# A change to a kernel

A Trainium2 kernel in Tile for eight cores. Each change is traced through the code before it is run; then its result is given, and at the end why.

## The inputs

From the reference program:

~~~python
kernel_name = 'mk_decoder_preln_d1_seqx_r2_84d666'
~~~

The reference program's inputs, by name, type and shape, before any split over the cores:

~~~text
x: bfloat16 [16, 100, 512]
ctx_1024: bfloat16 [16, 722, 512]
L0_attn_WQ: bfloat16 [512, 2048]
L0_attn_bQ: bfloat16 [2048]
L0_attn_WK: bfloat16 [512, 512]
L0_attn_bK: bfloat16 [512]
L0_attn_WV: bfloat16 [512, 2048]
L0_attn_bV: bfloat16 [2048]
L0_attn_WO: bfloat16 [512, 512]
L0_attn_bO: bfloat16 [512]
L0_attn_sink_scalars: bfloat16 [64]
L0_attn_v_nulls: bfloat16 [64, 32]
L0_xattn_Wq: bfloat16 [512, 512]
L0_xattn_bq: bfloat16 [512]
L0_xattn_Wk: bfloat16 [512, 512]
L0_xattn_bk: bfloat16 [512]
L0_xattn_Wv: bfloat16 [512, 512]
L0_xattn_bv: bfloat16 [512]
L0_xattn_Wo: bfloat16 [512, 512]
L0_xattn_bo: bfloat16 [512]
L0_ffn_w_freq_real: bfloat16 [512, 512]
L0_ffn_w_freq_imag: bfloat16 [512, 512]
L0_ffn_bias: bfloat16 [512]
~~~

## The kernel

This version passes the check below.

~~~python
import numpy as np
import ml_dtypes
import concourse.bass as bass
from concourse import mybir
F32 = mybir.dt.float32
BF = mybir.dt.bfloat16
ALU = mybir.AluOpType
ACTF = mybir.ActivationFunctionType
AX = mybir.AxisListType
T = 100
KV = 722
HK = 361
NB = 2
BIG = float(2**40)
NEG = -30000.0
SCALE = float(1.0 / np.sqrt(np.float32(32.0)))
def input_shard_spec():
    ax = ("core_a", "core_b", "hbm")
    return {"x": (ax, None, None), "ctx_1024": (ax, None, None)}
def _tables():
    bf = ml_dtypes.bfloat16
    t = {}
    p = np.arange(128)
    rm = np.zeros((128, 128), np.float32)
    for i in range(64):
        rm[2 * i + 1, 2 * i] = -1.0
        rm[2 * i, 2 * i + 1] = 1.0
    bones = (p[:, None] // 32 == p[None, :] // 32).astype(np.float32)
    d = p % 32
    inv = 1.0 / 10000.0 ** (2.0 * (d // 2) / 32.0)
    ang = np.arange(T)[None, :] * inv[:, None]
    eye = np.eye(128, dtype=np.float32)
    t["pa"] = np.concatenate([eye, -eye, rm, bones, np.cos(ang), np.sin(ang)], 1).astype(np.float32).astype(bf)
    q = np.arange(T)[:, None]
    k = np.arange(T)[None, :]
    dist = q - k
    masks = np.stack([(dist >= g) & (dist < h) for h, g in [(16, 0), (128, 16), (128, 0)]], 0)
    mb = np.where(masks, 0.0, NEG)
    zb = np.where((~masks).any(-1), 0.0, NEG)
    t["pb"] = np.concatenate(
        [
            mb.transpose(1, 0, 2).reshape(T, 300),
            mb.transpose(2, 0, 1).reshape(T, 300),
            (~masks).astype(np.float32).transpose(2, 0, 1).reshape(T, 300),
            np.repeat(zb.T[:, :, None], 16, 2).reshape(T, 48),
        ],
        1,
    ).astype(np.float32).astype(bf)
    sel = np.zeros((128, 6, T), np.float32)
    for r, row in enumerate((0, 1, 2, 3, 4, 32)):
        sel[row, r, :] = 4.0 if r == 3 else 1.0
    t["sel"] = sel.astype(bf)
    ne = np.zeros((65, 48, 101), np.float32)
    for h in range(48):
        ne[h, h, :] = -1.0
    t["negE"] = ne.astype(bf)
    n = np.arange(512)
    w = 2 * np.pi * ((n[:, None] * n[None, :]) % 512) / 512.0
    t["dftc"] = np.cos(w).astype(np.float32).astype(bf)
    t["dfts"] = np.sin(w).astype(np.float32).astype(bf)
    return t
def kernel(tc, ins, outs):
    nc = tc.nc
    out = outs[0]
    dram = {k: nc.inline_tensor(v, name="tb_" + k) for k, v in _tables().items()}
    with (
        tc.sbuf_pool(name="const", bufs=1) as cp,
        tc.sbuf_pool(name="work", bufs=2) as wp,
        tc.sbuf_pool(name="topk", bufs=3) as kp,
        tc.psum_pool(name="ps", bufs=1) as pp,
    ):
        def b1(shape, dtype=F32, name="b1"):
            full = pp.tile([128, 512] if dtype == F32 else [128, 1024], dtype, name=name, tag="b1", bufs=4)
            n = int(np.prod(shape[1:]))
            v = full[0 : shape[0], 0:n]
            if len(shape) == 3:
                v = v.rearrange("p (a b) -> p a b", a=shape[1])
            elif len(shape) == 4:
                v = v.rearrange("p (a b c) -> p a b c", a=shape[1], b=shape[2])
            return v
        def b2(name, tag):
            return pp.tile([128, 2, 512], F32, name=name, tag=tag, bufs=1)
        nc.scalar.preload_act_table_set("natural_log_exp_and_others")
        x_sb = cp.tile([T, NB, 512], BF, name="x_sb")
        nc.sync.dma_start(out=x_sb[:], in_=ins["x"][:, :, :].rearrange("b t c -> t b c"))
        def load_const(k, eng):
            a = dram[k]
            tl = cp.tile(list(a.shape), BF, name="c_" + k)
            eng.dma_start(out=tl[:], in_=a[:])
            return tl
        pa = load_const("pa", nc.sync)
        ident, nident, rot, bones = (pa[:, i * 128 : (i + 1) * 128] for i in range(4))
        cosT = pa[:, 512 : 512 + T]
        sinT = pa[:, 512 + T : 512 + 2 * T]
        rowt = cp.tile([40, 128], BF, name="rowt")
        def rows(r0, name, n0, n1):
            nr = (n1 - n0) // 128
            nc.scalar.dma_start(
                out=rowt[r0 : r0 + nr, :], in_=ins[name][n0:n1].rearrange("(r p) -> r p", p=128)
            )
        rows(0, "L0_attn_bQ", 0, 1536)
        rows(12, "L0_attn_bK", 0, 512)
        rows(16, "L0_xattn_bq", 0, 512)
        rows(20, "L0_xattn_bk", 0, 512)
        rows(24, "L0_xattn_bv", 0, 512)
        rows(28, "L0_attn_bV", 1536, 2048)
        nc.scalar.dma_start(
            out=rowt[32:36, :],
            in_=ins["L0_attn_v_nulls"][48:64, :].rearrange("(r j) d -> r (j d)", j=4),
        )
        nc.scalar.dma_start(
            out=rowt[36:40, :].rearrange("r (j d) -> r j d", d=32),
            in_=ins["L0_attn_sink_scalars"][48:64].rearrange("(r j) -> r j", j=4)[:, :, None].to_broadcast([4, 4, 32]),
        )
        def load_w(name, c0, c1, tag, eng, slot=None):
            tl = cp.tile([128, 4, c1 - c0], BF, name=tag, tag=slot or tag)
            eng.dma_start(out=tl[:], in_=ins[name][:, c0:c1].rearrange("(c p) o -> p c o", p=128))
            return tl
        wk = load_w("L0_attn_WK", 0, 512, "wk", nc.sync)
        wq = [load_w("L0_attn_WQ", i * 512, (i + 1) * 512, f"wq{i}", nc.sync) for i in range(3)]
        pb = load_const("pb", nc.sync)
        maskb = pb[:, 0:300].rearrange("p (a k) -> p a k", a=3)
        maskbT = pb[:, 300:600].rearrange("p (a k) -> p a k", a=3)
        nmaskT = pb[:, 600:900].rearrange("p (a k) -> p a k", a=3)
        zb = pb[:, 900:948]
        sinkrow = cp.tile([65, 48], BF, name="sinkrow")
        nc.gpsimd.dma_start(out=sinkrow[64:65, :], in_=ins["L0_attn_sink_scalars"][0:48][None, :])
        sinkb = cp.tile([T, 48], BF, name="sinkb")
        nc.gpsimd.dma_start(out=sinkb[:], in_=ins["L0_attn_sink_scalars"][0:48].partition_broadcast(T))
        wv = [load_w("L0_attn_WV", i * 512, (i + 1) * 512, f"wv{i}", nc.sync) for i in range(3)]
        negE = load_const("negE", nc.sync)
        brow = cp.tile([128, 512], BF, name="brow")
        nc.gpsimd.memset(brow[:], 0.0)
        nc.gpsimd.dma_start(out=brow[0:3, :], in_=ins["L0_attn_bV"][0:1536].rearrange("(r o) -> r o", r=3))
        nc.gpsimd.dma_start(out=brow[3:4, :], in_=ins["L0_attn_bO"][:][None, :])
        nc.gpsimd.dma_start(out=brow[4:5, :], in_=ins["L0_ffn_bias"][:][None, :])
        sel = load_const("sel", nc.gpsimd)
        ctxT = [cp.tile([128, 4, 736], BF, name=f"ctxT{b}") for b in range(NB)]
        def tload_w(name, tag):
            tl = cp.tile([128, 4, 512], BF, name=tag)
            nc.sync.dma_start_transpose(out=tl[:], in_=ins[name][:, :])
            return tl
        nc.sync.dma_start_transpose(out=ctxT[0][:, :, 0:720], in_=ins["ctx_1024"][0][0:720, :])
        xwkT = tload_w("L0_xattn_Wk", "xwkT")
        wv.append(load_w("L0_attn_WV", 1536, 2048, "wv3", nc.sync))
        wo = load_w("L0_attn_WO", 0, 512, "wo", nc.sync)
        xwqT = tload_w("L0_xattn_Wq", "xwqT")
        xwvT = tload_w("L0_xattn_Wv", "xwvT")
        nc.sync.dma_start_transpose(out=ctxT[1][:, :, 0:720], in_=ins["ctx_1024"][1][0:720, :])
        xwoT = tload_w("L0_xattn_Wo", "xwoT")
        ctail = cp.tile([2, NB, 512], BF, name="ctail")
        nc.gpsimd.dma_start(out=ctail[:], in_=ins["ctx_1024"][:, 720:722, :].rearrange("b k c -> k b c"))
        xbo = cp.tile([33, 512], BF, name="xbo")
        nc.gpsimd.dma_start(out=xbo[32:33, :], in_=ins["L0_xattn_bo"][:][None, :])
        va = [cp.tile([101, 48, 33], BF, name=f"va{b}") for b in range(NB)]
        for b in range(NB):
            nc.gpsimd.memset(va[b][:, :, 32:33], 1.0)
            nc.gpsimd.dma_start(
                out=va[b][100:101, :, 0:32], in_=ins["L0_attn_v_nulls"][0:48, :][None, :, :]
            )
        pcol = cp.tile([128, 40], F32, name="pcol")
        pt = b1([128, 40], BF, "pcol_ps")
        nc.tensor.transpose(pt, rowt[:], ident[0:40, 0:40])
        nc.vector.tensor_copy(out=pcol[:], in_=pt)
        def do_tanh(dst, src, tmp):
            nc.scalar.activation(out=tmp, in_=src, func=ACTF.Exp, scale=2.0)
            nc.vector.tensor_scalar(out=tmp, in0=tmp, scalar1=1.0, scalar2=None, op0=ALU.add)
            nc.vector.reciprocal(tmp, tmp)
            nc.vector.tensor_scalar(out=dst, in0=tmp, scalar1=-2.0, scalar2=1.0, op0=ALU.mult, op1=ALU.add)
        th1 = cp.tile([T, 48], F32, name="th1")
        zt = cp.tile([T, 48], F32, name="zt")
        do_tanh(zt[:], sinkb[:], th1[:])
        nc.vector.tensor_tensor(out=zt[:], in0=zt[:], in1=zb, op=ALU.max)
        th2 = cp.tile([65, 48], F32, name="th2")
        do_tanh(negE[64:65, :, 100], sinkrow[64:65, :], th2[64:65, :])
        ts3 = cp.tile([128, 4], F32, name="ts3")
        th3 = cp.tile([128, 4], F32, name="th3")
        do_tanh(ts3[:], pcol[:, 36:40], th3[:])
        mx3 = cp.tile([128, 4], F32, name="mx3")
        nc.vector.tensor_scalar(out=mx3[:], in0=ts3[:], scalar1=0.0, scalar2=None, op0=ALU.max)
        c3a = cp.tile([128, 4], F32, name="c3a")
        nc.scalar.activation(out=c3a[:], in_=mx3[:], func=ACTF.Exp, scale=-1.0)
        c3b = cp.tile([128, 4], F32, name="c3b")
        nc.vector.tensor_sub(c3b[:], ts3[:], mx3[:])
        nc.scalar.activation(out=c3b[:], in_=c3b[:], func=ACTF.Exp)
        z3 = cp.tile([128, 4], F32, name="z3")
        nc.vector.scalar_tensor_tensor(out=z3[:], in0=c3a[:], scalar=float(T), in1=c3b[:], op0=ALU.mult, op1=ALU.add)
        nc.vector.reciprocal(z3[:], z3[:])
        nc.vector.tensor_mul(c3a[:], c3a[:], z3[:])
        nc.vector.tensor_mul(c3b[:], c3b[:], z3[:])
        o3c = cp.tile([128, 4], F32, name="o3c")
        nc.vector.scalar_tensor_tensor(out=o3c[:], in0=pcol[:, 28:32], scalar=float(T), in1=c3a[:], op0=ALU.mult, op1=ALU.mult)
        nc.vector.tensor_mul(c3b[:], c3b[:], pcol[:, 32:36])
        nc.vector.tensor_add(o3c[:], o3c[:], c3b[:])
        def layernorm(src, dst, nm):
            st = wp.tile([T, 6], F32, name="st" + nm, tag="lnst")
            mv = wp.tile([T, 2], F32, name="mv" + nm, tag="lnmv")
            rs = wp.tile([T, 1], F32, name="rs" + nm, tag="lnrs")
            nc.vector.bn_stats(out=st[:], in_=src)
            nc.vector.bn_aggr(out=mv[:], in_=st[:])
            nc.vector.tensor_scalar(out=rs[:], in0=mv[:, 1:2], scalar1=1e-5, scalar2=None, op0=ALU.add)
            nc.scalar.activation(out=rs[:], in_=rs[:], func=ACTF.Ln)
            nc.scalar.activation(out=rs[:], in_=rs[:], func=ACTF.Exp, scale=-0.5)
            nc.vector.tensor_scalar(
                out=dst, in0=src, scalar1=mv[:, 0:1], scalar2=rs[:, 0:1], op0=ALU.subtract, op1=ALU.mult
            )
        def transpose4(src, dst, nm):
            ps = b1([128, 4, T], BF, "tp" + nm)
            for c in range(4):
                nc.tensor.transpose(ps[:, c, :], src[:, c * 128 : (c + 1) * 128], ident[0:T, 0:T])
            nc.vector.tensor_copy(out=dst, in_=ps)
        xT = cp.tile([128, 4, NB * T], BF, name="xT")
        for b in range(NB):
            xn = wp.tile([T, 512], BF, name="xn", tag="xn")
            layernorm(x_sb[:, b, :], xn[:], f"a{b}")
            transpose4(xn, xT[:, :, b * T : (b + 1) * T], f"a{b}")
        qh = cp.tile([128, 12, NB * T], BF, name="qh")
        kz = [cp.tile([128, 4, NB * T], BF, name=f"kz{j}") for j in range(4)]
        for j in range(4):
            nc.gpsimd.memset(kz[j][:], 0.0)
        def qk_proj(w, col0, bias0):
            ps = b1([128, 2, NB * T], F32, "qkps")
            for u in range(2):
                for c in range(4):
                    nc.tensor.matmul(
                        ps[:, u, :], lhsT=w[:, c, col0 + u * 128 : col0 + (u + 1) * 128], rhs=xT[:, c, :],
                        start=(c == 0), stop=(c == 3),
                    )
            a = wp.tile([128, 2, NB * T], BF, name="qka", tag="qka", bufs=3)
            for u in range(2):
                nc.scalar.activation(
                    out=a[:, u, :], in_=ps[:, u, :], func=ACTF.Identity, bias=pcol[:, bias0 + u : bias0 + u + 1]
                )
            af = a[:].rearrange("p u t -> p (u t)")
            sq = wp.tile([128, 2 * NB * T], BF, name="qksq", tag="qksq", bufs=3)
            nc.gpsimd.tensor_tensor(out=sq[:], in0=af, in1=af, op=ALU.mult)
            return a, sq
        def qk_rope(a, sq, is_k, dst0, tag):
            W4 = 2 * NB * T
            af = a[:].rearrange("p u t -> p (u t)")
            sr = b2("ssrt", tag)
            ss = sr[:, 0, 0:W4]
            rt = sr[:, 1, 0:W4]
            nc.tensor.matmul(rt, lhsT=rot, rhs=af, start=True, stop=True)
            nc.tensor.matmul(ss, lhsT=bones, rhs=sq[:], start=True, stop=True)
            rs = wp.tile([128, W4], F32, name="qkrs", tag="qkrs", bufs=2)
            if is_k:
                nc.scalar.activation(out=rs[:], in_=ss, func=ACTF.Ln)
            else:
                nc.scalar.activation(out=rs[:], in_=ss, func=ACTF.Ln, scale=1.0 / 32.0, bias=epsq[:, 0:1])
            rsb = wp.tile([128, W4], BF, name="qkrsb", tag="qkrsb", bufs=2)
            nc.scalar.activation(out=rsb[:], in_=rs[:], func=ACTF.Exp, scale=-0.5)
            c4 = cosT[:, None, :].to_broadcast([128, 4, T])
            s4 = sinT[:, None, :].to_broadcast([128, 4, T])
            t1 = wp.tile([128, 4, T], BF, name="qkt1", tag="qkt1", bufs=2)
            nc.vector.tensor_tensor(out=t1[:], in0=af.rearrange("p (a t) -> p a t", t=T), in1=c4, op=ALU.mult)
            t2 = wp.tile([128, 4, T], BF, name="qkt2", tag="qkt2", bufs=2)
            nc.vector.tensor_tensor(out=t2[:], in0=rt.rearrange("p (a t) -> p a t", t=T), in1=s4, op=ALU.mult)
            nc.vector.tensor_tensor(out=t1[:], in0=t1[:], in1=t2[:], op=ALU.add)
            t1f = t1[:].rearrange("p a t -> p (a t)")
            if is_k:
                for j in range(4):
                    nc.vector.tensor_tensor(
                        out=kz[j][32 * j : 32 * j + 32, dst0 : dst0 + 2, :].rearrange("p u t -> p (u t)"),
                        in0=t1f[32 * j : 32 * j + 32, :], in1=rsb[32 * j : 32 * j + 32, :], op=ALU.mult,
                    )
            else:
                nc.vector.tensor_tensor(
                    out=qh[:, dst0 : dst0 + 2, :].rearrange("p u t -> p (u t)"), in0=t1f, in1=rsb[:], op=ALU.mult
                )
        epsq = cp.tile([128, 1], F32, name="epsq")
        nc.vector.memset(epsq[:], float(np.finfo(np.float32).eps))
        units = [(wk, u * 256, 12 + 2 * u, True, 2 * u) for u in range(2)]
        units += [(wq[u // 2], (u % 2) * 256, 2 * u, False, 2 * u) for u in range(6)]
        prev = None
        for n, (w_, c_, b_, isk, d_) in enumerate(units):
            cur = qk_proj(w_, c_, b_)
            if prev is not None:
                qk_rope(*prev)
            prev = (*cur, isk, d_, ("s1", "s2")[n % 2])
        qk_rope(*prev)
        def values(b):
            for br in range(3):
                ps = b1([T, 512], F32, "vps")
                for c in range(4):
                    nc.tensor.matmul(ps, lhsT=xT[:, c, b * T : (b + 1) * T], rhs=wv[br][:, c, :], start=(c == 0), stop=False)
                nc.tensor.matmul(ps, lhsT=sel[:, br, :], rhs=brow[:], start=False, stop=True)
                nc.scalar.copy(
                    out=va[b][0:T, br * 16 : (br + 1) * 16, 0:32], in_=ps.rearrange("p (h d) -> p h d", d=32)
                )
                yield
        o3 = cp.tile([128, 4, NB], F32, name="o3")
        def branch3():
            xs = cp.tile([128, 4, NB], BF, name="xs")
            xsf = cp.tile([128, 4, NB], F32, name="xsf")
            nc.vector.tensor_reduce(
                out=xsf[:], in_=xT[:].rearrange("p c (b t) -> p c b t", b=NB), axis=AX.X, op=ALU.add
            )
            nc.vector.tensor_copy(out=xs[:], in_=xsf[:])
            ps = b1([128, 4, NB], F32, "v3ps")
            for g in range(4):
                for c in range(4):
                    nc.tensor.matmul(
                        ps[:, g, :], lhsT=wv[3][:, c, g * 128 : (g + 1) * 128], rhs=xs[:, c, :], start=(c == 0), stop=(c == 3)
                    )
            nc.vector.tensor_tensor(out=o3[:], in0=ps, in1=c3a[:, :, None].to_broadcast([128, 4, NB]), op=ALU.mult)
            nc.vector.tensor_tensor(out=o3[:], in0=o3[:], in1=o3c[:, :, None].to_broadcast([128, 4, NB]), op=ALU.add)
        mxT = [cp.tile([65, T], BF, name=f"mxT{b}") for b in range(NB)]
        for b in range(NB):
            nc.vector.memset(mxT[b][:], 0.0)
            nc.vector.memset(mxT[b][64:65, :], 1.0)
        x1 = [cp.tile([T, 512], F32, name=f"x1_{b}") for b in range(NB)]
        e0t = [None, None]
        def attn_max(b, wide):
            ts = slice(b * T, (b + 1) * T)
            mxa = wp.tile([T, 48], F32, name="mxa", tag="mxa")
            step = 2 if wide else 1
            for un in range(0, 12, step):
                if wide:
                    full = b2("sps", ("s1", "s2")[(un // 2) % 2])
                    pss = [full[0:T, w, 0 : 4 * T].rearrange("p (j t) -> p j t", j=4) for w in range(2)]
                else:
                    pss = [b1([T, 4, T], F32, "sps")]
                for w, ps in enumerate(pss):
                    br, g = (un + w) // 4, (un + w) % 4
                    nc.tensor.matmul(
                        ps, lhsT=ident[0:T, 0:T], rhs=maskb[:, br : br + 1, :].to_broadcast([T, 4, T]),
                        start=True, stop=False,
                    )
                    for j in range(4):
                        nc.tensor.matmul(
                            ps[:, j, :], lhsT=qh[:, un + w, ts], rhs=kz[j][:, g, ts], start=False, stop=(j == 3)
                        )
                if wide:
                    nc.vector.tensor_reduce(
                        out=mxa[:, un * 4 : un * 4 + 8].rearrange("p (w j) -> p w j", w=2),
                        in_=full[0:T, :, 0 : 4 * T].rearrange("p w (j t) -> p w j t", j=4), axis=AX.X, op=ALU.max,
                    )
                else:
                    nc.vector.tensor_reduce(out=mxa[:, un * 4 : un * 4 + 4], in_=pss[0], axis=AX.X, op=ALU.max)
                yield
            mxb = wp.tile([T, 48], BF, name="mxb", tag="mxb")
            nc.vector.tensor_tensor(out=mxb[:], in0=mxa[:], in1=zt[:], op=ALU.max)
            e0 = wp.tile([T, 48], F32, name="e0", tag="e0")
            nc.scalar.activation(out=e0[:], in_=mxb[:], func=ACTF.Exp, scale=-1.0)
            pst = b1([48, T], BF, "mxtps")
            nc.tensor.transpose(pst, mxb[:], ident[0:T, 0:T])
            nc.scalar.copy(out=mxT[b][0:48, :], in_=pst)
            e0t[b] = e0
            yield
        def attn_out(b):
            e0 = e0t[b]
            ts = slice(b * T, (b + 1) * T)
            obs = []
            for br in range(3):
                ob = wp.tile([T, 16, 32], BF, name=f"ob{br}", tag=f"ob{br}", bufs=1)
                obs.append(ob)
                for hf in range(2):
                    h0 = br * 16 + hf * 8
                    pts = []
                    for g in (2 * hf, 2 * hf + 1):
                        un = br * 4 + g
                        ps = b1([101, 4, T], F32, "stps")
                        for j in range(4):
                            nc.tensor.matmul(
                                ps[:, j, :], lhsT=negE[:, un * 4 + j, :], rhs=mxT[b][:], start=(j == 0), stop=False,
                                skip_group_check=True,
                            )
                        nc.tensor.matmul(
                            ps[0:T], lhsT=ident[0:T, 0:T], rhs=maskbT[:, br : br + 1, :].to_broadcast([T, 4, T]),
                            start=False, stop=False, skip_group_check=True,
                        )
                        for j in range(4):
                            nc.tensor.matmul(
                                ps[0:T, j, :], lhsT=kz[j][:, g, ts], rhs=qh[:, un, ts], start=False, stop=(j == 3),
                                skip_group_check=True,
                            )
                        pt_ = wp.tile([101, 4, T], BF, name="pT", tag="pT", bufs=2)
                        nc.scalar.activation(out=pt_[:], in_=ps, func=ACTF.Exp)
                        pts.append(pt_)
                    ups = b1([T, 8, 33], F32, "ups")
                    nc.tensor.matmul(ups, lhsT=nmaskT[:, br, :], rhs=va[b][0:T, h0 : h0 + 8, :], start=True, stop=True)
                    eu = wp.tile([T, 8, 33], BF, name="eu", tag="eu", bufs=2)
                    nc.vector.tensor_tensor(
                        out=eu[:], in0=ups, in1=e0[:, h0 : h0 + 8, None].to_broadcast([T, 8, 33]), op=ALU.mult
                    )
                    ops = b1([T, 8, 33], F32, "ops")
                    nc.tensor.matmul(ops, lhsT=ident[0:T, 0:T], rhs=eu[:], start=True, stop=False)
                    for h in range(8):
                        nc.tensor.matmul(
                            ops[:, h, :], lhsT=pts[h // 4][:, h % 4, :], rhs=va[b][:, h0 + h, :], start=False, stop=(h == 7)
                        )
                    rz = wp.tile([T, 8], F32, name="rz", tag="rz")
                    nc.vector.reciprocal(rz[:], ops[:, :, 32])
                    nc.vector.tensor_tensor(
                        out=ob[:, hf * 8 : hf * 8 + 8, :], in0=ops[:, :, 0:32],
                        in1=rz[:, :, None].to_broadcast([T, 8, 32]), op=ALU.mult,
                    )
                    yield
            ot = b1([128, 4, T], F32, "otps")
            for g in range(4):
                for br in range(3):
                    nc.tensor.matmul(
                        ot[:, g, :], lhsT=obs[br][:].rearrange("p h d -> p (h d)")[:, g * 128 : (g + 1) * 128],
                        rhs=ident[0:T, 0:T], start=(br == 0), stop=(br == 2),
                    )
            oT = wp.tile([128, 4, T], BF, name="oT", tag="oT")
            nc.vector.tensor_tensor(
                out=oT[:], in0=ot, in1=o3[:, :, b : b + 1].to_broadcast([128, 4, T]), op=ALU.add
            )
            ps = b1([T, 512], F32, "wops")
            nc.tensor.matmul(ps, lhsT=sel[:, 3, :], rhs=brow[:], start=True, stop=False)
            for c in range(4):
                nc.tensor.matmul(ps, lhsT=oT[:, c, :], rhs=wo[:, c, :], start=False, stop=(c == 3))
            nc.vector.scalar_tensor_tensor(
                out=x1[b][:], in0=ps, scalar=0.25, in1=x_sb[:, b, :], op0=ALU.mult, op1=ALU.add
            )
            yield
        kT = [cp.tile([128, 4, KV], BF, name=f"kT{b}") for b in range(NB)]
        vx = [cp.tile([128, 6, 512], BF, name=f"vx{b}") for b in range(NB)]
        def ctx_tail(b):
            ps = b1([128, 4, 2], BF, "ctps")
            for c in range(4):
                nc.tensor.transpose(ps[:, c, :], ctail[0:2, b, c * 128 : (c + 1) * 128], ident[0:2, 0:2])
            nc.vector.tensor_copy(out=ctxT[b][:, :, 720:722], in_=ps)
        def ctx_k(b, g, tag):
            ps = b2("kps", tag)
            for hf in range(2):
                for c in range(4):
                    nc.tensor.matmul(
                        ps[:, hf, 0:HK], lhsT=xwkT[:, c, g * 128 : (g + 1) * 128],
                        rhs=ctxT[b][:, c, hf * HK : (hf + 1) * HK], start=(c == 0), stop=(c == 3),
                    )
            nc.scalar.activation(
                out=kT[b][:, g, :].rearrange("p (a k) -> p a k", a=2), in_=ps[:, :, 0:HK], func=ACTF.Identity,
                bias=pcol[:, 20 + g : 21 + g],
            )
        def ctx_v(b, m):
            n = min(128, KV - m * 128)
            ps = b1([n, 512], F32, "xvps")
            for c in range(4):
                nc.tensor.matmul(
                    ps, lhsT=ctxT[b][:, c, m * 128 : m * 128 + n], rhs=xwvT[:, c, :], start=(c == 0), stop=(c == 3)
                )
            nc.scalar.copy(out=vx[b][0:n, m, :], in_=ps)
        qz = [cp.tile([128, 4, 3, 4, 32], BF, name=f"qz{b}") for b in range(NB)]
        qr = cp.tile([128, 8 * 144], BF, name="qr")
        for b in range(NB):
            nc.gpsimd.memset(qz[b][:], 0.0)
        nc.gpsimd.memset(qr[:], 0.0)
        qrv = qr[:].rearrange("p (a n) -> p a n", n=144)
        def xq(b):
            xn = wp.tile([T, 512], BF, name="xn2", tag="xn")
            layernorm(x1[b][:], xn[:], f"b{b}")
            xnT = wp.tile([128, 4, T], BF, name="xnT", tag="xnT")
            transpose4(xn, xnT[:], f"b{b}")
            ps = b1([128, 4, T], F32, "xqps")
            for g in range(4):
                for c in range(4):
                    nc.tensor.matmul(
                        ps[:, g, :], lhsT=xwqT[:, c, g * 128 : (g + 1) * 128], rhs=xnT[:, c, :], start=(c == 0), stop=(c == 3)
                    )
            q = wp.tile([128, 4, T], F32, name="xq", tag="xq", bufs=1)
            nc.vector.tensor_tensor(
                out=q[:], in0=ps, in1=pcol[:, 16:20, None].to_broadcast([128, 4, T]), op=ALU.add
            )
            for j in range(4):
                sl = slice(32 * j, 32 * j + 32)
                nc.scalar.mul(
                    out=qz[b][sl, :, :, j, :], in_=q[sl, :, 0:96].rearrange("p g (i s) -> p g i s", s=32), mul=SCALE
                )
                nc.vector.tensor_scalar(
                    out=qrv[sl, 4 * b : 4 * b + 4, 4 * j : 4 * j + 4], in0=q[sl, :, 96:100], scalar1=SCALE, scalar2=None,
                    op0=ALU.mult,
                )
        es = [cp.tile([128, 768], BF, name=f"es{i}") for i in range(2)]
        for e in es:
            nc.gpsimd.memset(e[:, KV:768], 0.0)
        aoT = [cp.tile([128, 4, T], BF, name=f"aoT{b}") for b in range(NB)]
        cst = cp.tile([128, 2], F32, name="cst")
        nc.vector.memset(cst[:, 0:1], -1.0)
        nc.vector.memset(cst[:, 1:2], BIG)
        H2 = 181
        H3 = HK - H2
        def scores(ps, parts, more):
            for hf in range(2):
                for n, (lhs, kt) in enumerate(parts):
                    nc.tensor.matmul(
                        ps[:, hf, 0:HK], lhsT=lhs, rhs=kt[:, hf * HK : (hf + 1) * HK],
                        start=(n == 0), stop=(n == len(parts) - 1 and not more),
                    )
        def st_scores(t):
            s1 = b2("s1", "s1")
            scores(s1, t["parts"], False)
            s = kp.tile([128, 2, HK], F32, name="s", tag="s", bufs=4)
            nc.scalar.copy(out=s[:], in_=s1[:, :, 0:HK])
            t["s"] = s
        def st_fold(t):
            s = t["s"]
            hi = kp.tile([128, HK], F32, name="hi", tag="hi", bufs=2)
            nc.vector.tensor_tensor(out=hi[:], in0=s[:, 0, :], in1=s[:, 1, :], op=ALU.max)
            lo = kp.tile([128, HK], F32, name="lo", tag="lo", bufs=2)
            nc.gpsimd.tensor_tensor(out=lo[:], in0=s[:, 0, :], in1=hi[:], op=ALU.subtract)
            nc.gpsimd.tensor_tensor(out=lo[:], in0=lo[:], in1=s[:, 1, :], op=ALU.add)
            w = kp.tile([128, H2 + 16], F32, name="w", tag="w", bufs=3)
            nc.vector.tensor_tensor(out=w[:, 0:H3], in0=hi[:, 0:H3], in1=hi[:, H2:HK], op=ALU.max)
            nc.gpsimd.tensor_copy(out=w[:, H3:H2], in_=hi[:, H3:H2])
            lo2 = kp.tile([128, H3], F32, name="lo2", tag="lo2", bufs=2)
            nc.gpsimd.tensor_tensor(out=lo2[:], in0=hi[:, 0:H3], in1=w[:, 0:H3], op=ALU.subtract)
            nc.gpsimd.tensor_tensor(out=lo2[:], in0=lo2[:], in1=hi[:, H2:HK], op=ALU.add)
            t["w"], t["lo"], t["lo2"] = w, lo, lo2
        def st_top(t):
            w = t["w"]
            nc.vector.max(out=w[:, H2 : H2 + 8], in_=t["lo"][:])
            nc.vector.max(out=w[:, H2 + 8 : H2 + 16], in_=t["lo2"][:])
            m8 = kp.tile([128, 32], F32, name="m8", tag="m8", bufs=2)
            v = kp.tile([128, H2 + 16], F32, name="v", tag="v", bufs=1)
            src = w
            for r in range(4):
                nc.vector.max(out=m8[:, 8 * r : 8 * r + 8], in_=src[:])
                if r < 3:
                    nc.vector.match_replace(
                        out=v[:], in_to_replace=m8[:, 8 * r : 8 * r + 8], in_values=src[:], imm_value=-3.0e38
                    )
                    src = v
            bt = kp.tile([128, 4], F32, name="bt", tag="bt", bufs=4)
            nc.vector.tensor_tensor(out=bt[:, 0:2], in0=m8[:, 0:32:31], in1=cst[:], op=ALU.mult)
            nc.gpsimd.tensor_tensor(out=bt[:, 2:3], in0=bt[:, 0:1], in1=m8[:, 31:32], op=ALU.add)
            nc.gpsimd.tensor_scalar(
                out=bt[:, 3:4], in0=bt[:, 2:3], scalar1=BIG * 2.0**-22, scalar2=bt[:, 1:2], op0=ALU.mult, op1=ALU.add
            )
            t["bt"] = bt
        def st_exp(t):
            bt = t["bt"]
            r_ = kp.tile([128, 2, HK], BF, name="r", tag="r", bufs=2)
            nc.scalar.activation(out=r_[:], in_=t["s"][:], func=ACTF.Relu, scale=-BIG, bias=bt[:, 3:4])
            s2 = b2("s2", "s2")
            scores(s2, t["parts"], True)
            for hf in range(2):
                nc.tensor.matmul(s2[:, hf, 0:HK], lhsT=nident, rhs=r_[:, hf, :], start=False, stop=True)
            e = es[t["n"] % 2]
            z = kp.tile([128, 2], F32, name="z", tag="z", bufs=2)
            nc.scalar.activation(
                out=e[:, 0:KV].rearrange("p (a k) -> p a k", a=2), in_=s2[:, :, 0:HK], func=ACTF.Exp, bias=bt[:, 0:1],
                accum_out=z[:, 0:1],
            )
            nc.vector.reciprocal(z[:, 1:2], z[:, 0:1])
            dg = kp.tile([128, 128], BF, name="dg", tag="dg", bufs=2)
            nc.gpsimd.tensor_scalar(out=dg[:], in0=ident, scalar1=z[:, 1:2], scalar2=1.0, op0=ALU.mult, op1=ALU.mult)
            t["e"], t["dg"] = e, dg
        def st_pv(t):
            e, dg = t["e"], t["dg"]
            pT = kp.tile([128, 6, 128], BF, name="xpT", tag="xpT", bufs=2)
            for hf in range(2):
                ps = b1([128, 3, 128], F32, "ptps")
                for c in range(3):
                    cc = hf * 3 + c
                    nc.tensor.matmul(ps[:, c, :], lhsT=e[:, cc * 128 : (cc + 1) * 128], rhs=dg[:], start=True, stop=True)
                nc.scalar.copy(out=pT[:, 3 * hf : 3 * hf + 3, :], in_=ps)
            if t["kind"] is not None:
                b, g, i = t["kind"]
                oz = b1([128, 32], F32, "oz")
                for j in range(4):
                    sl = slice(32 * j, 32 * j + 32)
                    for c in range(6):
                        n = min(128, KV - c * 128)
                        nc.tensor.matmul(
                            oz[sl, :], lhsT=vx[b][0:n, c, (4 * g + j) * 32 : (4 * g + j + 1) * 32], rhs=pT[0:n, c, sl],
                            start=(c == 0), stop=(c == 5),
                        )
                nc.scalar.copy(out=aoT[b][:, g, 32 * i : 32 * i + 32], in_=oz)
                return
            o = b1([128, 8, 16], F32, "or")
            for a in range(8):
                b, g = a // 4, a % 4
                for c in range(6):
                    n = min(128, KV - c * 128)
                    nc.tensor.matmul(
                        o[:, a, :], lhsT=vx[b][0:n, c, g * 128 : (g + 1) * 128], rhs=pT[0:n, c, a * 16 : (a + 1) * 16],
                        start=(c == 0), stop=(c == 5),
                    )
            for j in range(4):
                sl = slice(32 * j, 32 * j + 32)
                for b in range(NB):
                    (nc.vector.tensor_copy if b else nc.scalar.copy)(
                        out=aoT[b][sl, :, 96:100], in_=o[sl, 4 * b : 4 * b + 4, 4 * j : 4 * j + 4]
                    )
        def ffn_q(part, m):
            ps = b1([128, 512], F32, "fqps")
            sl = slice(m * 128, (m + 1) * 128)
            pairs = [(ff["wfr"], ff["dc"]), (ff["wfi"], ff["ds"])] if part == 0 else [(ff["nwfr"], ff["dc"]), (ff["wfr"], ff["ds"])]
            if part == 1:
                pairs = [(ff["wfr"], ff["ds"]), (ff["nwfr"], ff["dc"])]
            n = 0
            for w, f in pairs:
                for c in range(4):
                    nc.tensor.matmul(ps, lhsT=w[:, c, sl], rhs=f[:, c, :], start=(n == 0), stop=(n == 7))
                    n += 1
            nc.scalar.copy(out=(ff["qfr"] if part == 0 else ff["qfi"])[:, m, :], in_=ps)
        def ffn_m(m):
            ps = b1([128, 512], F32, "fmps")
            sl = slice(m * 128, (m + 1) * 128)
            n = 0
            for w, f in [(ff["qfr"], ff["dc"]), (ff["qfi"], ff["ds"])]:
                for c in range(4):
                    nc.tensor.matmul(ps, lhsT=w[:, c, sl], rhs=f[:, c, :], start=(n == 0), stop=(n == 7))
                    n += 1
            nc.scalar.mul(out=ff["mf"][:, m, :], in_=ps, mul=1.0 / 512.0)
        def ffn_prep():
            nc.gpsimd.tensor_scalar(out=ff["nwfr"][:], in0=ff["wfi"][:], scalar1=-1.0, scalar2=1.0, op0=ALU.mult, op1=ALU.mult)
        mine = [cp.tile([T, 512], BF, name=f"mine{b}") for b in range(NB)]
        def bias_row():
            bvc = cp.tile([128, 4], BF, name="bvc")
            nc.vector.tensor_copy(out=bvc[:], in_=pcol[:, 24:28])
            psf = b1([128, 512], F32, "brps")
            ps = psf[32:33, :]
            for c in range(4):
                nc.tensor.matmul(ps, lhsT=bvc[:, c : c + 1], rhs=xwoT[:, c, :], start=(c == 0), stop=(c == 3))
            nc.vector.tensor_tensor(out=brow[32:33, :], in0=ps, in1=xbo[32:33, :], op=ALU.add)
        def tail(b):
            ps = b1([T, 512], F32, "xops")
            nc.tensor.matmul(ps, lhsT=sel[:, 5, :], rhs=brow[:], start=True, stop=False)
            for c in range(4):
                nc.tensor.matmul(ps, lhsT=aoT[b][:, c, :], rhs=xwoT[:, c, :], start=False, stop=(c == 3))
            x2 = wp.tile([T, 512], F32, name="x2", tag="x2", bufs=1)
            nc.vector.tensor_tensor(out=x2[:], in0=ps, in1=x1[b][:], op=ALU.add)
            xn = wp.tile([T, 512], BF, name="xn3", tag="xn")
            layernorm(x2[:], xn[:], f"c{b}")
            xnT = wp.tile([128, 4, T], BF, name="xnT3", tag="xnT")
            transpose4(xn, xnT[:], f"c{b}")
            ps2 = b1([T, 512], F32, "ffps")
            nc.tensor.matmul(ps2, lhsT=sel[:, 4, :], rhs=brow[:], start=True, stop=False)
            for c in range(4):
                nc.tensor.matmul(ps2, lhsT=xnT[:, c, :], rhs=ff["mf"][:, c, :], start=False, stop=(c == 3))
            nc.vector.tensor_tensor(out=mine[b][:], in0=ps2, in1=x2[:], op=ALU.add)
        def gather(b):
            with tc.collective(replica_groups=[list(range(8))], shared_outs=[every[b][:]], sems=1) as cc:
                (recv,) = cc.sems
                cc.remote_dma_broadcast_einops(every[b][:], mine[b][:], remote_sem=recv, repeat="R p f -> S p R f")
                cc.wait_inc(recv, 16, acquire=[every[b][:]])
            nc.sync.dma_start(out=out[:, :, :].rearrange("(r b) t c -> b t r c", b=NB)[b], in_=every[b][:])
        def drain(*gens):
            for g_ in gens:
                for _ in g_:
                    pass
        drain(values(0), attn_max(0, True))
        ctx_tail(0)
        for g in range(4):
            ctx_k(0, g, ("s1", "s2")[g % 2])
        branch3()
        drain(attn_out(0))
        xq(0)
        for m in range(6):
            ctx_v(0, m)
        ff = {}
        def ff_load():
            wfr = load_w("L0_ffn_w_freq_real", 0, 512, "wfr", nc.sync, "wk")
            wfi = load_w("L0_ffn_w_freq_imag", 0, 512, "wfi", nc.sync, "wq0")
            dc = cp.tile([128, 4, 512], BF, name="dc", tag="wq1")
            nc.sync.dma_start(out=dc[:], in_=dram["dftc"][:].rearrange("(c p) o -> p c o", p=128))
            ds = cp.tile([128, 4, 512], BF, name="ds", tag="wq2")
            nc.sync.dma_start(out=ds[:], in_=dram["dfts"][:].rearrange("(c p) o -> p c o", p=128))
            qfr = cp.tile([128, 4, 512], BF, name="qfr", tag="wv0")
            qfi = cp.tile([128, 4, 512], BF, name="qfi", tag="wv1")
            mf = cp.tile([128, 4, 512], BF, name="mf", tag="wv2")
            nwfr = cp.tile([128, 4, 512], BF, name="nwfr", tag="wv3")
            ff.update(wfr=wfr, wfi=wfi, dc=dc, ds=ds, qfr=qfr, qfi=qfi, mf=mf, nwfr=nwfr)
            ffn_prep()
            bias_row()
        def extras():
            yield from values(1)
            yield from attn_max(1, False)
            yield from attn_out(1)
            xq(1)
            yield
            ff_load()
            ctx_tail(1)
            for g in range(4):
                ctx_k(1, g, "s1")
                yield
            for m in range(6):
                ctx_v(1, m)
                yield
            for m in range(4):
                ffn_q(0, m)
                yield
                ffn_q(1, m)
                yield
            for m in range(4):
                ffn_m(m)
                yield
        tiles = [
            dict(kind=(b, g, i), parts=[(qz[b][:, g, i].rearrange("p j s -> p (j s)"), kT[b][:, g])])
            for b in range(NB) for g in range(4) for i in range(3)
        ]
        rest = dict(kind=None, parts=[(qr[:, a * 128 : (a + 1) * 128], kT[a // 4][:, a % 4]) for a in range(8)])
        tiles.insert(12, rest)
        for n, t in enumerate(tiles):
            t["n"] = n
        ex = extras()
        NT = len(tiles)
        for n in range(NT + 4):
            if n < NT:
                st_scores(tiles[n])
            if 0 <= n - 1 < NT:
                st_fold(tiles[n - 1])
            if 0 <= n - 3 < NT:
                st_exp(tiles[n - 3])
            if 0 <= n - 2 < NT:
                st_top(tiles[n - 2])
            if 0 <= n - 4 < NT:
                st_pv(tiles[n - 4])
            for _ in range(5 if n < 12 else 3):
                next(ex, None)
            if n == 19:
                drain(ex)
                every = [cp.tile([T, 8, 512], BF, name=f"every{b}", tag=("c_negE", "ctxT0")[b]) for b in range(NB)]
                tail(0)
                gather(0)
        tail(1)
        gather(1)
~~~

## The check

Each version is built for the chip and then run in the instruction-level simulator with its race detector on. The run must end, and the outputs must be finite and agree with the reference within bounds. A version can fail by a data race, a semaphore race, a deadlock, NaN or inf, wrong values, a read of memory that it has not written, or a refusal by the build. The simulator fills memory that was never written with NaN and refuses most reads of bytes that still belong to an earlier tile. Tile gives a tile its slot at its first write; tiles of one tag take their slots in the order in which the code first writes them, while other ready work may be reordered; a deadlock over slots is found when the kernel is built.

## Change 1, to the kernel above

~~~diff
--- before.py
+++ after.py
@@ -56,8 +56,12 @@
     t["negE"] = ne.astype(bf)
     n = np.arange(512)
     w = 2 * np.pi * ((n[:, None] * n[None, :]) % 512) / 512.0
-    t["dftc"] = np.cos(w).astype(np.float32).astype(bf)
-    t["dfts"] = np.sin(w).astype(np.float32).astype(bf)
+    co, si = np.cos(w), np.sin(w)
+    def cut(ms, width):
+        a = np.stack([m.reshape(4, 128, 512 // width, width) for m in ms], 0)
+        return a.transpose(3, 2, 1, 0, 4).reshape(512 // width, 128, -1).astype(np.float32).astype(bf)
+    t["fq"] = cut([co, si, -co], 128)
+    t["fm"] = cut([co, si], 256)
     return t
 def kernel(tc, ins, outs):
     nc = tc.nc
@@ -81,6 +85,7 @@
         def b2(name, tag):
             return pp.tile([128, 2, 512], F32, name=name, tag=tag, bufs=1)
         nc.scalar.preload_act_table_set("natural_log_exp_and_others")
+        pid = nc.sync.partition_id()
         x_sb = cp.tile([T, NB, 512], BF, name="x_sb")
         nc.sync.dma_start(out=x_sb[:], in_=ins["x"][:, :, :].rearrange("b t c -> t b c"))
         def load_const(k, eng):
@@ -482,6 +487,8 @@
         nc.vector.memset(cst[:, 1:2], BIG)
         H2 = 181
         H3 = HK - H2
+        WW = H2 + 24
+        vio = cp.tile([128, 25, 3], F32, name="vio")
         def scores(ps, parts, more):
             for hf in range(2):
                 for n, (lhs, kt) in enumerate(parts):
@@ -497,24 +504,24 @@
             t["s"] = s
         def st_fold(t):
             s = t["s"]
-            hi = kp.tile([128, HK], F32, name="hi", tag="hi", bufs=2)
-            nc.vector.tensor_tensor(out=hi[:], in0=s[:, 0, :], in1=s[:, 1, :], op=ALU.max)
+            hi = kp.tile([128, KV], F32, name="hi", tag="hi", bufs=2)
+            nc.vector.tensor_tensor(out=hi[:, 0:HK], in0=s[:, 0, :], in1=s[:, 1, :], op=ALU.max)
             lo = kp.tile([128, HK], F32, name="lo", tag="lo", bufs=2)
-            nc.gpsimd.tensor_tensor(out=lo[:], in0=s[:, 0, :], in1=hi[:], op=ALU.subtract)
+            nc.gpsimd.tensor_tensor(out=lo[:], in0=s[:, 0, :], in1=hi[:, 0:HK], op=ALU.subtract)
             nc.gpsimd.tensor_tensor(out=lo[:], in0=lo[:], in1=s[:, 1, :], op=ALU.add)
-            w = kp.tile([128, H2 + 16], F32, name="w", tag="w", bufs=3)
+            w = kp.tile([128, WW], F32, name="w", tag="w", bufs=3)
             nc.vector.tensor_tensor(out=w[:, 0:H3], in0=hi[:, 0:H3], in1=hi[:, H2:HK], op=ALU.max)
             nc.gpsimd.tensor_copy(out=w[:, H3:H2], in_=hi[:, H3:H2])
             lo2 = kp.tile([128, H3], F32, name="lo2", tag="lo2", bufs=2)
-            nc.gpsimd.tensor_tensor(out=lo2[:], in0=hi[:, 0:H3], in1=w[:, 0:H3], op=ALU.subtract)
-            nc.gpsimd.tensor_tensor(out=lo2[:], in0=lo2[:], in1=hi[:, H2:HK], op=ALU.add)
+            nc.vector.tensor_tensor(out=lo2[:], in0=hi[:, 0:H3], in1=hi[:, H2:HK], op=ALU.min)
             t["w"], t["lo"], t["lo2"] = w, lo, lo2
         def st_top(t):
             w = t["w"]
             nc.vector.max(out=w[:, H2 : H2 + 8], in_=t["lo"][:])
-            nc.vector.max(out=w[:, H2 + 8 : H2 + 16], in_=t["lo2"][:])
+            nc.vector.max(out=w[:, H2 + 8 : H2 + 16], in_=t["lo2"][:, 0 : H3 // 2])
+            nc.vector.max(out=w[:, H2 + 16 : H2 + 24], in_=t["lo2"][:, H3 // 2 : H3])
             m8 = kp.tile([128, 32], F32, name="m8", tag="m8", bufs=2)
-            v = kp.tile([128, H2 + 16], F32, name="v", tag="v", bufs=1)
+            v = kp.tile([128, WW], F32, name="v", tag="v", bufs=1)
             src = w
             for r in range(4):
                 nc.vector.max(out=m8[:, 8 * r : 8 * r + 8], in_=src[:])
@@ -523,6 +530,24 @@
                         out=v[:], in_to_replace=m8[:, 8 * r : 8 * r + 8], in_values=src[:], imm_value=-3.0e38
                     )
                     src = v
+            nc.gpsimd.tensor_tensor(
+                out=vio[:, t["n"], :], in0=w[:, H2 + 7 : WW : 8], in1=m8[:, 31:32].to_broadcast([128, 3]), op=ALU.subtract
+            )
+            cut_bias(t, m8)
+        def st_top_plain(t):
+            s = t["s"][:].rearrange("p a k -> p (a k)")
+            m8 = kp.tile([128, 32], F32, name="m8", tag="m8", bufs=2)
+            v = kp.tile([128, KV], F32, name="vp", tag="hi", bufs=2)
+            src = s
+            for r in range(4):
+                nc.vector.max(out=m8[:, 8 * r : 8 * r + 8], in_=src)
+                if r < 3:
+                    nc.vector.match_replace(
+                        out=v[:], in_to_replace=m8[:, 8 * r : 8 * r + 8], in_values=src, imm_value=-3.0e38
+                    )
+                    src = v[:]
+            cut_bias(t, m8)
+        def cut_bias(t, m8):
             bt = kp.tile([128, 4], F32, name="bt", tag="bt", bufs=4)
             nc.vector.tensor_tensor(out=bt[:, 0:2], in0=m8[:, 0:32:31], in1=cst[:], op=ALU.mult)
             nc.gpsimd.tensor_tensor(out=bt[:, 2:3], in0=bt[:, 0:1], in1=m8[:, 31:32], op=ALU.add)
@@ -585,29 +610,38 @@
                     (nc.vector.tensor_copy if b else nc.scalar.copy)(
                         out=aoT[b][sl, :, 96:100], in_=o[sl, 4 * b : 4 * b + 4, 4 * j : 4 * j + 4]
                     )
-        def ffn_q(part, m):
-            ps = b1([128, 512], F32, "fqps")
-            sl = slice(m * 128, (m + 1) * 128)
-            pairs = [(ff["wfr"], ff["dc"]), (ff["wfi"], ff["ds"])] if part == 0 else [(ff["nwfr"], ff["dc"]), (ff["wfr"], ff["ds"])]
-            if part == 1:
-                pairs = [(ff["wfr"], ff["ds"]), (ff["nwfr"], ff["dc"])]
+        def ffn_q(part):
+            ps = b1([128, 4, 128], F32, "fqps")
+            pairs = [(ff["wfr"], 0), (ff["wfi"], 1)] if part == 0 else [(ff["wfr"], 1), (ff["wfi"], 2)]
+            for m in range(4):
+                n = 0
+                for w, f in pairs:
+                    for c in range(4):
+                        nc.tensor.matmul(
+                            ps[:, m, :], lhsT=w[:, c, m * 128 : (m + 1) * 128], rhs=ff["fq"][:, c, f, :],
+                            start=(n == 0), stop=(n == 7),
+                        )
+                        n += 1
+                yield
+            nc.scalar.copy(out=ff["q"][:, part], in_=ps)
+            yield
+        def ffn_m():
+            ps = b1([128, 256], F32, "fmps")
             n = 0
-            for w, f in pairs:
+            for part in range(2):
                 for c in range(4):
-                    nc.tensor.matmul(ps, lhsT=w[:, c, sl], rhs=f[:, c, :], start=(n == 0), stop=(n == 7))
+                    nc.tensor.matmul(
+                        ps, lhsT=ff["q"][:, part, c, :], rhs=ff["fm"][:, c, part, :], start=(n == 0), stop=(n == 7)
+                    )
                     n += 1
-            nc.scalar.copy(out=(ff["qfr"] if part == 0 else ff["qfi"])[:, m, :], in_=ps)
-        def ffn_m(m):
-            ps = b1([128, 512], F32, "fmps")
-            sl = slice(m * 128, (m + 1) * 128)
-            n = 0
-            for w, f in [(ff["qfr"], ff["dc"]), (ff["qfi"], ff["ds"])]:
-                for c in range(4):
-                    nc.tensor.matmul(ps, lhsT=w[:, c, sl], rhs=f[:, c, :], start=(n == 0), stop=(n == 7))
-                    n += 1
-            nc.scalar.mul(out=ff["mf"][:, m, :], in_=ps, mul=1.0 / 512.0)
-        def ffn_prep():
-            nc.gpsimd.tensor_scalar(out=ff["nwfr"][:], in0=ff["wfi"][:], scalar1=-1.0, scalar2=1.0, op0=ALU.mult, op1=ALU.mult)
+            ml = cp.tile([128, 256], BF, name="ml")
+            nc.scalar.mul(out=ml[:], in_=ps, mul=1.0 / 512.0)
+            mg = cp.tile([128, 8, 256], BF, name="mg", tag="wv2")
+            with tc.collective(replica_groups=[list(range(8))], shared_outs=[mg[:]], sems=1) as cc:
+                (recv,) = cc.sems
+                cc.remote_dma_broadcast_einops(mg[:], ml[:], remote_sem=recv, repeat="R p f -> S p R f")
+                cc.wait_inc(recv, 16, acquire=[mg[:]])
+            ff["mf"] = mg[:].rearrange("p (c h) f -> p c (h f)", c=4)
         mine = [cp.tile([T, 512], BF, name=f"mine{b}") for b in range(NB)]
         def bias_row():
             bvc = cp.tile([128, 4], BF, name="bvc")
@@ -656,16 +690,18 @@
         def ff_load():
             wfr = load_w("L0_ffn_w_freq_real", 0, 512, "wfr", nc.sync, "wk")
             wfi = load_w("L0_ffn_w_freq_imag", 0, 512, "wfi", nc.sync, "wq0")
-            dc = cp.tile([128, 4, 512], BF, name="dc", tag="wq1")
-            nc.sync.dma_start(out=dc[:], in_=dram["dftc"][:].rearrange("(c p) o -> p c o", p=128))
-            ds = cp.tile([128, 4, 512], BF, name="ds", tag="wq2")
-            nc.sync.dma_start(out=ds[:], in_=dram["dfts"][:].rearrange("(c p) o -> p c o", p=128))
-            qfr = cp.tile([128, 4, 512], BF, name="qfr", tag="wv0")
-            qfi = cp.tile([128, 4, 512], BF, name="qfi", tag="wv1")
-            mf = cp.tile([128, 4, 512], BF, name="mf", tag="wv2")
-            nwfr = cp.tile([128, 4, 512], BF, name="nwfr", tag="wv3")
-            ff.update(wfr=wfr, wfi=wfi, dc=dc, ds=ds, qfr=qfr, qfi=qfi, mf=mf, nwfr=nwfr)
-            ffn_prep()
+            fq = cp.tile([128, 4, 3, 128], BF, name="fq", tag="wq1")
+            nc.sync.dma_start(
+                out=fq[:].rearrange("p a b c -> p (a b c)"),
+                in_=dram["fq"][bass.ds(pid // 2, 1), :, :].rearrange("o p f -> p (o f)"),
+            )
+            fm = cp.tile([128, 4, 2, 256], BF, name="fm", tag="wq2")
+            nc.sync.dma_start(
+                out=fm[:].rearrange("p a b c -> p (a b c)"),
+                in_=dram["fm"][bass.ds(pid % 2, 1), :, :].rearrange("o p f -> p (o f)"),
+            )
+            q = cp.tile([128, 2, 4, 128], BF, name="fqq", tag="wv0")
+            ff.update(wfr=wfr, wfi=wfi, fq=fq, fm=fm, q=q)
             bias_row()
         def extras():
             yield from values(1)
@@ -681,14 +717,10 @@
             for m in range(6):
                 ctx_v(1, m)
                 yield
-            for m in range(4):
-                ffn_q(0, m)
-                yield
-                ffn_q(1, m)
-                yield
-            for m in range(4):
-                ffn_m(m)
-                yield
+            yield from ffn_q(0)
+            yield from ffn_q(1)
+            ffn_m()
+            yield
         tiles = [
             dict(kind=(b, g, i), parts=[(qz[b][:, g, i].rearrange("p j s -> p (j s)"), kT[b][:, g])])
             for b in range(NB) for g in range(4) for i in range(3)
@@ -716,6 +748,24 @@
                 drain(ex)
                 every = [cp.tile([T, 8, 512], BF, name=f"every{b}", tag=("c_negE", "ctxT0")[b]) for b in range(NB)]
                 tail(0)
-                gather(0)
+        vm = cp.tile([128, 1], F32, name="vm")
+        nc.vector.tensor_reduce(out=vm[:], in_=vio[:].rearrange("p n c -> p (n c)"), axis=AX.X, op=ALU.max)
+        onec = cp.tile([128, 1], BF, name="onec")
+        nc.gpsimd.memset(onec[:], 1.0)
+        vb = cp.tile([128, 1], BF, name="vb")
+        nc.vector.tensor_scalar(out=vb[:], in0=vm[:], scalar1=0.0, scalar2=None, op0=ALU.is_gt)
+        vps = b1([1, 1], F32, "vps_")
+        nc.tensor.matmul(vps, lhsT=vb[:], rhs=onec[:], start=True, stop=True)
+        vi = cp.tile([1, 1], mybir.dt.int32, name="vi")
+        nc.vector.tensor_copy(out=vi[:], in_=vps)
+        flag = nc.values_load(vi[0:1, 0:1], min_val=0, max_val=128)
+        with tc.If(flag > 0):
+            for t in tiles:
+                st_scores(t)
+                st_top_plain(t)
+                st_exp(t)
+                st_pv(t)
+            tail(0)
+        gather(0)
         tail(1)
         gather(1)
~~~

### Trace

1. The diff, in order.
 - `_tables`: `dftc` and `dfts` become `fq` (4 blocks) and `fm` (2 blocks).
 - `pid = nc.sync.partition_id()`.
 - `WW = H2 + 24 = 205`; new const tile `vio` [128,25,3].
 - `st_fold`: `hi` widened from 361 to 722 fp32; `w` from 197 to 205; `lo2` by VectorE `min`.
 - `st_top`: two maxima over halves of `lo2`; writes `vio`. `st_top_plain` is new, with `vp` under tag `hi`. `cut_bias` is split off.
 - `ffn_q` and `ffn_m` compute one block per core, then a collective fills `mg` (tag `wv2`).
 - `ff_load`: `fq`, `fm`, `fqq` on tags `wq1`, `wq2`, `wv0`; `ffn_prep` removed.
 - End: `vm`, `onec`, `vb`, `vi`, PSUM `vps_`, `tc.If(flag > 0)`; `gather(0)` moves behind it.

2. Tables. `cut` stacks to (M,4,128,nb,width) and transposes (3,2,1,0,4) to (nb,128,4,M,width). For `fq` each row is 4*3*128 = 1536 elements, matching `[128,4,3,128]`. For `fm` it is 4*2*256 = 2048, matching `[128,4,2,256]`. The indices `pid // 2` (0 to 3) and `pid % 2` (0 or 1) fit, and both DMAs are issued from sync, where `pid` was made. The layout agrees.

3. Does the blocked product equal the old one? The old imaginary part was wfr·sin + (-wfi)·cos. The new pairs are `(ff["wfr"], 1), (ff["wfi"], 2)` with table 2 equal to -cos, so the result is the same. `q[:, part, c, :]` holds rows c*128.. of column block pid//2; used as `lhsT`, it gives output rows of block pid//2 and columns of half pid%2. Rank r lands in `mg[:, r, :]`, and `"p (c h) f -> p c (h f)"` reads r = 2c+h. For r = 0, 3, 7 that is (0,0), (1,1), (3,1). Correct.

4. Does `fqps` lose partial sums? Four groups share one bank. Group m=1 starts with `n == 0` only after m=0 ended with `n == 7`; the Trainium skill's PSUM page says that the first flag clears bits, not data. Finished data of m=0 stays. The bank is held over yields while `st_pv` takes `b1` slots. Extras up to that point make 3+13+7+1+4+6 = 34 yields, so this runs around n=6 to n=8. Each `ptps` or `oz` is released by its own ScalarE copy, and the remaining `fqps` matmuls depend on no other `b1` tile, so they can be scheduled. No cycle.

5. Slots. `wv0` and `wv2` are last read in `values(1)`, which precedes `ff_load` in the generator. `mg` is first written by the collective, with `shared_outs=[mg[:]]` and `cc.wait_inc(recv, 16, acquire=[mg[:]])` before `ff["mf"]` is read. The extras end with yield 45, within n=8, before `tail(0)` at n=19. Closed.

6. `vio` coverage. Tiles number 24+1 = 25, `t["n"]` runs 0 to 24, and `st_top` writes three elements each: `H2+7 : WW : 8` gives 188, 196, 204. All 75 are written before `vm` reduces them. The GpSimd operands are all in SBUF. `w` is not changed by `match_replace`, which writes `v`. The indices hold.

7. The flag. `vb` is 0 or 1, and the matmul with `onec` counts partitions into PSUM [1,1]. VectorE copies that to int32, and `values_load` is bounded by 128. The If replays tiles serially; `kT`, `qz`, `qr`, `vx`, `es` keep their own tags, so they live. `st_top_plain` reads `t["s"]` (722 contiguous) and writes all of `vp` before reading it. `tail(0)` rewrites `mine[0]` before `gather(0)`. A core that skips the branch still meets `gather(0)`, since it stands outside. Nothing is lost.

8. Does it fit in SBUF? Growth is about 4 KiB, so bytes per partition are added, each slot rounded to 32. Const pool:
 - x_sb 2048, c_pa 1440, rowt 256, nine weights 36864: 40608.
 - c_pb 1920, two sink tiles 192, c_negE 9696 (the `every0` on its tag is 8192), brow 1024, c_sel 1216: 54656.
 - ctxT0 8192 (through `every1`), ctxT1 5888, four xw 16384, ctail 2048, xbo 1024: 88192.
 - va 6336, pcol 160, th1/zt/th2 576, seven small 224, xT 1600, qh 4800, kz 6400, epsq 32, o3/xs/xsf 96: 108416.
 - mxT 448, x1 4096, kT 11584, vx 12288, qz 6144, qr 2304, es 3072, aoT 1600, cst 32: 149984.
 - vio 320, mine 2048, bvc 32, ml 512, vm/onec/vb/vi 128: 153024.

9. Work pool: layernorm 192, xn 2048, qka 2400, qksq 2400, qkrs 3200, qkrsb 1600, qkt1 1600, qkt2 1600, mxa/mxb/e0 960, ob 3072, pT 1600, eu 1088, rz 64, oT 1600, xnT 1600, xq 1600, x2 2048: 28672.
 Topk pool: s 4*2912 = 11648, hi 2*2912 = 5824, lo 2944, w 3*832 = 2496, lo2 1472, m8 256, v 832, bt 128, r 2944, z 64, dg 512, xpT 3072: 32192.

10. Total: 153024 + 28672 + 32192 = 213888. The Trainium skill's SBUF page gives 224 KiB active less 16 KiB of descriptor scratch, about 208 KiB = 212992. The sum is 896 over. Before the change `hi` took 2*1472, `w` 3*800, `v` 800, and the new const tiles were absent: 213888 - 2880 - 96 - 32 - 960 = 209920, which fits, consistent with the passing code. Without rounding the new total is near 212.8 thousand, just under, so the finding rests on the 32-byte rounding and on the exact size of the scratch.

11. Weighing. The arithmetic, the slots, the collective and the branch close. The widened `hi` (2880 more bytes) with `ml` and `vio` exceeds a headroom of 3072 by 896. Such a refusal comes at build, before anything runs and on every schedule. If the limit is slightly looser, the riskiest new access is the remote write into `mg`, closed by its `acquire`. The forecast is a build refusal for space, with real doubt because the margin is thin.

Verdict before the run: the build refuses it (chance of passing: 42 in 100).

### Result

The version was refused by the build.

~~~text
ValueError: Not enough space for pool "topk" with 31.4375 kb per partition, max_allocated=0 in MemoryType.SB. There was 30.40625 kb per partition left
Pool allocated at kernel.py:85
~~~

## Why change 1 failed

Another version passed the same check. Against the failing version:

~~~diff
--- before.py
+++ after.py
@@ -504,10 +504,10 @@
             t["s"] = s
         def st_fold(t):
             s = t["s"]
-            hi = kp.tile([128, KV], F32, name="hi", tag="hi", bufs=2)
-            nc.vector.tensor_tensor(out=hi[:, 0:HK], in0=s[:, 0, :], in1=s[:, 1, :], op=ALU.max)
+            hi = kp.tile([128, HK], F32, name="hi", tag="hi", bufs=2)
+            nc.vector.tensor_tensor(out=hi[:], in0=s[:, 0, :], in1=s[:, 1, :], op=ALU.max)
             lo = kp.tile([128, HK], F32, name="lo", tag="lo", bufs=2)
-            nc.gpsimd.tensor_tensor(out=lo[:], in0=s[:, 0, :], in1=hi[:, 0:HK], op=ALU.subtract)
+            nc.gpsimd.tensor_tensor(out=lo[:], in0=s[:, 0, :], in1=hi[:], op=ALU.subtract)
             nc.gpsimd.tensor_tensor(out=lo[:], in0=lo[:], in1=s[:, 1, :], op=ALU.add)
             w = kp.tile([128, WW], F32, name="w", tag="w", bufs=3)
             nc.vector.tensor_tensor(out=w[:, 0:H3], in0=hi[:, 0:H3], in1=hi[:, H2:HK], op=ALU.max)
@@ -537,7 +537,7 @@
         def st_top_plain(t):
             s = t["s"][:].rearrange("p a k -> p (a k)")
             m8 = kp.tile([128, 32], F32, name="m8", tag="m8", bufs=2)
-            v = kp.tile([128, KV], F32, name="vp", tag="hi", bufs=2)
+            v = cp.tile([128, KV], F32, name="vp", tag="wq0")
             src = s
             for r in range(4):
                 nc.vector.max(out=m8[:, 8 * r : 8 * r + 8], in_=src)
~~~

The builder's message decides the case: pool `topk` needs 31.4375 KiB per partition, which is 32192 bytes, and 30.40625 KiB, which is 31136, was left. The shortfall is 1056 bytes. `topk` is the last SBUF pool, after `const` and `work`.

The largest growth is in the tag of `hi = kp.tile([128, KV], F32, ... tag="hi", bufs=2)`, where `hi` is widened and `vp`, as wide, shares the tag. At 32-byte rounding a slot goes from 1472 to 2912 bytes, 2880 more for two. `w` and `v` add 128. In `const`, `vio`, `ml` and four one-element tiles add 960. Growth is 3968 in all.

The repair returns `hi` to `HK` and takes `vp` off its tag, so `topk` falls to 29312 bytes and fits with 1824 to spare. It moves `vp`, 2888 bytes, to `tag="wq0"`, a 4096-byte slot whose last user, `wfi`, is read only by `ffn_q`, before the replay. That costs no space and cures the shortage. Each of `hi` and `w` was smaller in the first passing kernel, which left room.

On a chip. The build refuses this version, so no program exists and nothing reaches a chip.

The trace in hindsight. The forecast was right. Steps 8 to 10 decided it: "32192" for the topk pool is the message's 31.4375 KiB exactly, so 32-byte rounding is confirmed.

Step 10, "896 over", is false against the message: 32192 - 31136 = 1056. The other 160 bytes lie in space or a limit that the trace did not count; the message does not say which.

Step 11 is false: "The widened `hi` (2880 more bytes) with `ml` and `vio` exceeds a headroom of 3072 by 896". Those three give 3712, which is 640 over; 896 needs the 128 of `w` and `v` and the 128 of the four small tiles.

The 3072 of step 11 rests on the same count, so the 160 bytes put it in doubt as well. The doubt about rounding is settled for `topk`; whether the exact limit or an uncounted use of space explains the 160 bytes is not. The branch itself is not run in the failing version.

To carry over. When a kernel near the SBUF limit widens a double-buffered tile or lets a wider, rarely used tile share its tag, add up every pool in bytes with 32-byte rounding, counting the extra bytes once per buffer.
